# A change to a kernel

A Trainium2 kernel in raw Bass. Each change is traced through the code before it is run; then its result is given, and at the end why.

## The inputs

From the reference program:

~~~python
kernel_name = 'mk_conv_attn_hybrid_d2_conv_nhwc768_r4_b21587'
~~~

The reference program's inputs, by name, type and shape:

~~~text
x: float32 [16, 16, 16, 192]
L0_conv_W1: float32 [48, 192]
L0_conv_b1: float32 [48]
L0_conv_W2: float32 [192, 48]
L0_conv_b2: float32 [192]
L1_attn_Wq: float32 [192, 192]
L1_attn_bq: float32 [192]
L1_attn_Wk: float32 [192, 16]
L1_attn_bk: float32 [16]
L1_attn_Wv: float32 [192, 16]
L1_attn_bv: float32 [16]
L1_ffn_gate_w: float32 [8, 192]
L1_ffn_gate_bank: float32 [8, 192, 384]
L1_ffn_up_bank: float32 [8, 192, 384]
L1_ffn_down_bank: float32 [8, 384, 192]
~~~

## The kernel

This version passes the check below. Parts that the changes do not touch are left out, as marked.

~~~python
from contextlib import ExitStack
import concourse.bass as bass
from concourse import mybir
F32 = mybir.dt.float32
F32R = mybir.dt.float32r
I32 = mybir.dt.int32
ALU = mybir.AluOpType
ACT = mybir.ActivationFunctionType
AX = mybir.AxisListType
P = 128
IMAGES, SIDE, C = 16, 16, 192
SEQ = SIDE * SIDE
# ... lines 13 to 15 left out
CB = C - P
HEADS, HD = 12, 16
QW = C + 3 * HD
KC, VC = C, C + 2 * HD
EXPERTS, HID = 8, 384
TILES = TOKENS // P
QT = 4
QUADS = TILES // QT
HT, HR = 2, 4
LAG = 3
LAG_OUT = LAG + 1
RING = 2
# ... lines 28 to 32 left out
TILES_USED = 2 * TOKENS // P + EXPERTS - 1
TILES_MAX = -(-TILES_USED // XR) * XR
GC = C + CB
ROW = GC + 8
EARLY = (QUADS - 2) * QT
EPS = 1e-5
SCALE = HD ** -0.5
def quad(i, s):
    return RING * i + s
def turned(i, r):
    return i + r // RING, r % RING
def made(n):
    return n + 1 + RING
def freed(n):
    return n + 1
# ... lines 48 to 52 left out
def program(nc, x, xT, w1, w2, lowpass, wqkv, cos, sin, gate, wgu, down, tri, ident, iotas, ytab, out):
# ... lines 54 to 56 left out
    with ExitStack() as whole:
        def keep(name, shape, dt=F32):
            return whole.enter_context(nc.sbuf_tensor(name, shape, dt))
        wa_hi = keep("wa_hi", [P, EXPERTS, 2 * HID], F32R)
        wa_lo = keep("wa_lo", [P, EXPERTS, 2 * HID], F32R)
        wb_hi = keep("wb_hi", [P, EXPERTS, 2 * HID], F32R)
        wb_lo = keep("wb_lo", [P, EXPERTS, 2 * HID], F32R)
        wd = keep("wd", [P, EXPERTS, 3, 2, C], F32R)
# ... lines 65 to 68 left out
        xs = keep("xs", [P, TILES, C])
        shift, rstd = keep("shift", [P, TILES]), keep("rstd", [P, TILES])
        lg = keep("lg", [P, TILES, EXPERTS])
        wqa, wqb = keep("wqa", [P, QW]), keep("wqb", [CB + 1, QW])
        gate_w = keep("gate_w", [P, 6 * EXPERTS])
# ... lines 74 to 76 left out
        later = [(wqa[:], wqkv[0:P, :]), (wqb[:], wqkv[P:C + 1, :]), (gate_w[:], gate)] + tables
        down_in = whole.enter_context(nc.semaphore("down_in"))
        conv_phase(nc, xs, shift, rstd, x_tiles, xT, w1, w2, lowpass, wgu, wa_hi, wa_lo, wb_hi, wb_lo, ytab, eye, ident,
                   later, down, wd, down_in)
        scattered = [whole.enter_context(nc.semaphore(f"scattered{s}")) for s in range(SR)]
        with ExitStack() as middle:
            choice = [middle.enter_context(nc.sbuf_tensor(n, [P, TILES, EXPERTS], F32)) for n in ("pr", "m1", "m2", "both", "gates", "desc")]
            attention_phase(nc, xs, shift, rstd, eye, wqa, wqb, cos_t, sin_t, gate_w, rows, row_tiles, wd, down_in, lg, choice, iotas[1], out, wa_hi)
            routing_phase(nc, lg, choice, tri, iotas, row_tiles, idx_map, tile_exp, switch, out, scattered)
        expert_phase(nc, eye, rows, out, wa_hi, wa_lo, wb_hi, wb_lo, wd, idx_map, tile_exp, switch, scattered)
# ... lines 87 to 93 left out
    def sem(self, name):
        return self.stack.enter_context(self.nc.semaphore(f"{self.phase}_{name}"))
def conv_phase(nc, xs, shift, rstd, x_tiles, xT, w1, w2, lowpass, wgu, wa_hi, wa_lo, wb_hi, wb_lo, ytab, eye, ident,
               later, down, wd, down_in):
    with ExitStack() as stack:
        a = Scope(nc, stack, "conv")
        w1a, w1b = a.sb("w1a", [P, P]), a.sb("w1b", [CB + 1, P])
        w2s = a.sb("w2s", [P, C])
        lp = a.sb("lp", [P, 2, SEQ])
        y_bias = a.sb("y_bias", [P, 1])
        xta, xtb = a.sb("xta", [P, RING, QT * P]), a.sb("xtb", [CB + 1, RING, QT * P])
# ... lines 105 to 109 left out
        w2_hi, w2_lo = a.sb("w2_hi", [P, C], F32R), a.sb("w2_lo", [P, C], F32R)
        stage = a.sb("stage", [P, RING, 2, 2 * HID])
# ... lines 112 to 119 left out
        stage_in = [a.sem(f"stage_in{s}") for s in range(RING)]
# ... lines 121 to 123 left out
        gelu_done, abs_done, hi_done = a.sem("gelu_done"), a.sem("abs_done"), a.sem("hi_done")
# ... lines 125 to 128 left out
        const_hi_done, const_lo_done, lob_done = (a.sem(n) for n in ("const_hi_done", "const_lo_done", "lob_done"))
        g_lo_done, yt_lo_done = a.sem("g_lo_done"), a.sem("yt_lo_done")
        g_made, w2_filled, wide = a.sem("g_made"), a.sem("w2_filled"), a.sem("wide")
        pool_turn, dve_turn = a.sem("pool_turn"), a.sem("dve_turn")
        with nc.Block() as block:
            @block.sync
            def _(sp):
                sp.wait_ge(wide, 2)
                sp.dma_start(w1a[:, 0:DH], w1[0:P, :]).then_inc(w1_in, 16)
                sp.dma_start(w1b[:, 0:DH], w1[P:C + 1, :]).then_inc(w1_in, 16)
                def load(i, s):
                    q = quad(i, s)
                    sp.wait_ge(w1_done, freed(q))
                    sp.dma_start(xta[:, s, :], xT[0:P, bass.ts(q, QT * P)]).then_inc(xt_in[s], 16)
                    sp.dma_start(xtb[0:CB, s, :], xT[P:C, bass.ts(q, QT * P)]).then_inc(xt_in[s], 16)
                def load_rows(i, s):
                    at = bass.ts(quad(i, s), QT)
                    sp.dma_start(xs[:, at, :], x_tiles[:, at, :]).then_inc(x_in[s], 16)
                def load_weights(i, s):
                    q = quad(i, s)
# ... lines 149 to 156 stand in the diff
                sp.wait_ge(w2_filled, 1)
                sp.dma_start(w2s[0:DH + 1, :], w2).then_inc(consts_in, 16)
                sp.dma_start(w2s[DP:DP + DH + 1, :], w2).then_inc(consts_in, 16)
                sp.dma_start(y_bias[:], ytab).then_inc(consts_in, 16)
                sp.dma_start(eye[:], ident).then_inc(consts_in, 16)
                load_rows(0, 0)
                load_rows(0, 1)
                load_weights(0, 0)
                with sp.Fori(1, QUADS // RING) as i:
                    for s in range(RING):
                        load(i, s)
                        load_rows(i, s)
                        load_weights(*turned(i, s - 1))
                load_weights(QUADS // RING - 1, 1)
                for dst, src in later:
                    sp.dma_start(dst, src).then_inc(later_in, 16)
                for e in range(EXPERTS):
                    sp.dma_start(wd[:, e, :, 1, :].bitcast(F32),
                                 down[e].rearrange("(k p) c -> p k c", p=P)).then_inc(down_in, 16)
                sp.wait_ge(later_in, 16 * len(later))
            @block.tensor
            def _(pe):
# ... lines 179 to 183 left out
                def in_product(i, s):
                    q = quad(i, s)
                    pe.wait_ge(xt_in[s], 32 * i + 32)
                    pe.wait_ge(gelu_done, freed(q))
                    for t in range(QT):
                        at = ps_w1[:, s, t * P:(t + 1) * P]
                        nc.tensor.matmul(at, xta[:, s, bass.ts(t, P)], w1a[:], start=True, stop=False)
                        last = nc.tensor.matmul(at, xtb[:, s, bass.ts(t, P)], w1b[:], start=False, stop=True)
                    last.then_inc(w1_done, 1)
                def lowpass_product(i, s):
                    q = quad(i, s)
                    pe.wait_ge(g_lo_done, made(q))
                    pe.wait_ge(abs_done, freed(q))
# ... lines 197 to 202 left out
                def out_product(i, s):
                    q = quad(i, s)
                    pe.wait_ge(yt_lo_done, made(q))
                    pe.wait_ge(added, freed(q))
                    for m in range(2):
                        for h in range(2):
                            at = ps_c[:, s, m, h * C:(h + 1) * C]
                            both = yt_hl[:, s, m, bass.ts(h, P)]
# ... lines 211 to 217 left out
                with pe.Fori(1, QUADS // RING) as i:
# ... lines 219 to 224 left out
                last = QUADS // RING - 1
# ... lines 226 to 229 left out
            def _(act):
                act.sem_inc(gelu_done, RING)
                act.sem_inc(abs_done, RING)
                act.sem_inc(hi_done, RING)
                act.wait_ge(consts_in, 5 * 16)
                act.wait_ge(filled, 2)
                nc.scalar.activation(lp_hi[:], lp[:], ACT.Copy)
                nc.scalar.activation(w2_hi[:], w2s[:], ACT.Copy).then_inc(const_hi_done, 1)
                def gelu(i, s):
                    q = quad(i, s)
                    act.wait_ge(w1_done, made(q))
                    act.wait_ge(fft_done, freed(q))
                    act.wait_ge(g_lo_done, freed(q))
                    nc.scalar.activation(g[:, s].rearrange("p h m d -> p m h d")[:, :, :, 0:DH],
                                         ps_w1[:, s].rearrange("p (m h d) -> p m h d", m=2, h=2)[:, :, :, 0:DH],
                                         ACT.Gelu).then_inc(g_made, 1)
                    act.wait_ge(g_made, q + 1)
                    nc.scalar.activation(g_hi[:, s], g[:, s], ACT.Copy).then_inc(gelu_done, 1)
                def magnitude(i, s):
                    q = quad(i, s)
                    act.wait_ge(fft_done, made(q))
                    act.wait_ge(w2_done, freed(q))
                    act.wait_ge(yt_lo_done, freed(q))
                    nc.scalar.activation(yt[:, s, :], ps_f[:, s, 0:SEQ], ACT.Abs, bias=y_bias[:, 0:1])
                    for m in range(2):
                        b = slice(DP * m, DP * (m + 1))
# ... lines 256 to 264 stand in the diff
                split(0, 0)
                with act.Fori(1, QUADS // RING) as i:
                    gelu(i, 0)
                    magnitude(i - 1, 1)
                    split(i - 1, 1)
                    gelu(i, 1)
                    magnitude(i, 0)
                    split(i, 0)
                last = QUADS // RING - 1
                magnitude(last, 1)
                split(last, 1)
            @block.gpsimd
            def _(pool):
                pool.sem_inc(lo_done, RING)
                pool.sem_inc(pow_done, RING)
                pool.sem_inc(eps_done, RING)
                pool.sem_inc(mean_done, RING)
                pool.sem_inc(dev_done, RING)
                nc.gpsimd.memset(g[:], 0.0).then_inc(filled, 1)
                nc.gpsimd.memset(half[:], -0.5).then_inc(filled, 1)
                pool.wait_ge(filled, 2)
                def split(i, s):
                    q = quad(i, s)
                    pool.wait_ge(hi_done, made(q))
                    pool.sem_inc(pool_turn, 1)
                    nc.gpsimd.tensor_tensor(wa_lo[:, q, :], stage[:, s, 0], wa_hi[:, q, :].bitcast(F32),
                                            ALU.subtract).then_inc(lo_done, 1)
                def deviation(i, s):
                    row_deviation(nc, pool, quad(i, s), s, mv, vtmp, minus, half, shift, rstd, mv_done, eps_done,
                                  pow_done, mean_done, dev_done, pool_turn)
                split(0, 0)
                with pool.Fori(1, QUADS // RING) as i:
                    split(i - 1, 1)
                    deviation(i - 1, 0)
                    split(i, 0)
                    deviation(i - 1, 1)
                last = QUADS // RING - 1
                split(last, 1)
                deviation(last, 0)
                deviation(last, 1)
            @block.vector
            def _(dve):
                nc.vector.memset(w1a[:], 0.0).then_inc(wide, 1)
                nc.vector.memset(w1b[:], 0.0).then_inc(wide, 1)
                nc.vector.memset(xtb[CB:CB + 1, :, :], 1.0).then_inc(bias_row, 1)
# ... lines 310 to 313 left out
                dve.sem_inc(lob_done, RING)
                dve.sem_inc(stats_done, RING)
                dve.sem_inc(mv_done, RING)
                def finish(i, s):
                    q = quad(i, s)
                    dve.wait_ge(x_in[s], 16 * i + 16)
                    dve.wait_ge(w2_done, made(q))
                    for m in range(2):
                        at = xs[:, bass.ts(2 * q + m, 2), :]
                        ins = nc.vector.tensor_tensor(
                            at, ps_c[:, s, m, 0:2 * C].rearrange("p (h c) -> p h c", h=2), at, ALU.add)
                    ins.then_inc(added, 1)
                    row_statistics(nc, dve, q, s, xs, stats, mv, added, stats_done, mv_done, pow_done, mean_done, dve_turn)
                dve.wait_ge(const_hi_done, 1)
                nc.vector.tensor_tensor(lp_lo[:], lp[:], lp_hi[:].bitcast(F32), ALU.subtract)
                nc.vector.tensor_tensor(w2_lo[:], w2s[:], w2_hi[:].bitcast(F32),
                                        ALU.subtract).then_inc(const_lo_done, 1)
                def g_low(i, s):
                    q = quad(i, s)
                    dve.wait_ge(gelu_done, made(q))
                    dve.wait_ge(fft_done, freed(q))
                    nc.vector.tensor_tensor(g_lo[:, s], g[:, s], g_hi[:, s].bitcast(F32),
                                            ALU.subtract).then_inc(g_lo_done, 1)
                def yt_low(i, s):
                    q = quad(i, s)
                    dve.wait_ge(abs_done, made(q))
                    dve.wait_ge(w2_done, freed(q))
                    for m in range(2):
                        b, o = slice(DP * m, DP * (m + 1)), slice(DP * (1 - m), DP * (2 - m))
                        ins = nc.vector.tensor_tensor(yt_hl[o, s, m, :], yt[b, s], yt_hl[b, s, m, :].bitcast(F32),
                                                      ALU.subtract)
                    ins.then_inc(yt_lo_done, 1)
# ... lines 346 to 353 stand in the diff
                split(0, 0)
                with dve.Fori(1, QUADS // RING) as i:
                    g_low(i, 0)
                    yt_low(i - 1, 1)
                    finish(i - 1, 0)
                    split(i - 1, 1)
                    g_low(i, 1)
                    yt_low(i, 0)
                    finish(i - 1, 1)
                    split(i, 0)
                last = QUADS // RING - 1
                yt_low(last, 1)
                finish(last, 0)
                finish(last, 1)
                split(last, 1)
def row_statistics(nc, dve, q, s, xs, stats, mv, written, stats_done, mv_done, pow_done, mean_done, dve_turn):
    dve.wait_ge(written, made(q))
    dve.sem_inc(dve_turn, 1)
    for t in range(QT):
        ins = nc.vector.bn_stats(stats[:, s, t, :], xs[:, QT * q + t, :])
    ins.then_inc(stats_done, 1)
    dve.wait_ge(stats_done, made(q))
    dve.wait_ge(pow_done, freed(q))
    dve.wait_ge(mean_done, freed(q))
    dve.sem_inc(dve_turn, 1)
    for t in range(QT):
        ins = nc.vector.bn_aggr(mv[:, s, t, :], stats[:, s, t, :])
    ins.then_inc(mv_done, 1)
def row_deviation(nc, pool, q, s, mv, vtmp, minus, half, shift, rstd, mv_done, eps_done, pow_done, mean_done,
# ... lines 383 to 389 left out
    nc.gpsimd.tensor_tensor(rstd[:, bass.ts(q, QT)], vtmp[:, s, :], half[:, 0:1].broadcast_to([P, QT]),
# ... lines 391 to 394 left out
    nc.gpsimd.tensor_tensor(shift[:, bass.ts(q, QT)], minus[:, s, :], rstd[:, bass.ts(q, QT)],
                            ALU.mult).then_inc(dev_done, 1)
def normalise(nc, q, xs, shift, rstd, dst):
    for t in range(QT):
        at = QT * q + t
        ins = nc.vector.tensor_scalar(dst[:, t, :], xs[:, at, :], rstd[:, bass.ds(at, 1)],
                                      shift[:, bass.ds(at, 1)], ALU.mult, ALU.add)
    return ins
def normalise_on_scalar(nc, q, xs, shift, rstd, dst):
    for t in range(QT):
        at = QT * q + t
        ins = nc.scalar.activation(dst[:, t, :], xs[:, at, :], ACT.Identity, bias=shift[:, bass.ds(at, 1)],
                                   scale=rstd[:, bass.ds(at, 1)])
    return ins
def transposes(nc, src, eye, bank_a, bank_b):
    for t in range(QT):
        nc.tensor.transpose(bank_a[:, bass.ts(t, P)], src[:, t, 0:P], eye[:])
        ins = nc.tensor.transpose(bank_b[0:CB, bass.ts(t, P)], src[:, t, P:C], eye[:])
    return ins
def attention_phase(nc, xs, shift, rstd, eye, wqa, wqb, cos_t, sin_t, gate_w, rows, row_tiles, wd, down_in, lg, choice, desc_table, out, wa_hi):
    pr, desc = choice[0], choice[5]
    with ExitStack() as stack:
        a = Scope(nc, stack, "attn")
        xn, xr = a.sb("xn", [P, RING, QT, C]), a.sb("xr", [P, RING, QT, C])
        xa, xb = a.sb("xa", [P, RING, QT * P]), a.sb("xb", [CB + 1, RING, QT * P])
        ra = a.sb("ra", [P, 6 * P])
        qkv = a.sb("qkv", [P, RING, QT, QW])
# ... lines 422 to 424 left out
        score, diff = a.sb("score", [P, RING, QT * HEADS]), a.sb("diff", [P, RING, QT * HEADS])
        ex, den = a.sb("ex", [P, RING, QT * HEADS]), a.sb("den", [P, RING, QT * HEADS])
        rec, wt = a.sb("rec", [P, RING, QT * HEADS]), a.sb("wt", [P, RING, QT * HEADS])
        stats, mv = a.sb("stats", [P, RING, QT, 6]), a.sb("mv", [P, RING, QT, 2])
        vtmp, half = a.sb("vtmp", [P, RING, QT]), a.sb("half", [P, 1])
        minus = a.sb("minus", [P, RING, QT])
        zero = a.sb("zero", [P, ROW])
        ps_a, ps_b = a.ps("ps_a", [P, 512]), a.ps("ps_b", [CB, 512])
        ps_ra, ps_rb = a.ps("ps_ra", [P, 512]), a.ps("ps_rb", [P, 512])
        ps_q = a.ps("ps_q", [P, RING, 2, 512])
        ps_lg = slice(2 * QW, 2 * QW + QT * EXPERTS)
        stored, filled, bias_row = a.sem("stored"), a.sem("filled"), a.sem("bias_row")
        xn_done, tr_done, ev_done = a.sem("xn_done"), a.sem("tr_done"), a.sem("ev_done")
        qkv_done, cp_done, kk_done = a.sem("qkv_done"), a.sem("cp_done"), a.sem("kk_done")
        rope_step = a.sem("rope_step")
        prod_done, score_done, diff_done = a.sem("prod_done"), a.sem("score_done"), a.sem("diff_done")
        ex_done, den_done, rec_done, wt_done = a.sem("ex_done"), a.sem("den_done"), a.sem("rec_done"), a.sem("wt_done")
        pv_done, res_done = a.sem("pv_done"), a.sem("res_done")
        stats_done, mv_done = a.sem("stats_done"), a.sem("mv_done")
# ... lines 444 to 449 stand in the diff
        rows_out = [a.sem(f"rows_out{s}") for s in range(RING)]
        base_out = [a.sem(f"base_out{s}") for s in range(RING)]
        out_tiles = out[0:TOKENS, :].rearrange("(t p) c -> p t c", p=P)
        last = QUADS // RING - 1
        with nc.Block() as block:
            @block.sync
            def _(sp):
                for s in range(RING):
                    sp.sem_inc(rows_out[s], 32)
                sp.dma_start(desc[:], desc_table).then_inc(desc_in, 16)
                sp.wait_ge(filled, 2)
                sp.dma_start(rows[TOKENS:TOKENS + P, :], zero[:]).then_inc(stored, 16)
                def store(i, s):
                    q = quad(i, s)
                    sp.wait_ge(xr_done, made(q))
                    sp.dma_start(row_tiles[:, bass.ts(q, QT), 0:C], xr[:, s]).then_inc(rows_out[s], 16)
                    sp.dma_start(row_tiles[:, bass.ts(q, QT), C:GC], xr[:, s, :, P:C]).then_inc(rows_out[s], 16)
                    sp.wait_ge(res_done, made(q))
                    sp.dma_start(out_tiles[:, bass.ts(q, QT), :], xs[:, bass.ts(q, QT), :]).then_inc(base_out[s], 16)
                with sp.Fori(0, QUADS // RING) as i:
                    for s in range(RING):
                        store(i, s)
                sp.wait_ge(stored, 16)
                for s in range(RING):
                    sp.wait_ge(rows_out[s], 32 * (QUADS // RING + 1))
                    sp.wait_ge(base_out[s], 16 * (QUADS // RING))
            @block.tensor
            def _(pe):
                pe.sem_inc(tr_done, RING)
                pe.sem_inc(rtr_done, RING)
                pe.sem_inc(qkv_done, RING)
                def keep_busy(bank, n):
                    for _ in range(n):
                        nc.tensor.matmul(bank[:, 0:HID], wa_hi[:, 0, 0:P], wa_hi[:, 0, 0:HID], start=True, stop=True)
                def turn(i, s):
                    q = quad(i, s)
                    pe.wait_ge(xn_done, made(q))
                    pe.wait_ge(ev_done, q + RING)
                    transposes(nc, xn[:, s], eye, ps_a, ps_b).then_inc(tr_done, 1)
# ... lines 489 to 526 stand in the diff
            def _(act):
                act.sem_inc(ev_done, RING)
                act.sem_inc(xr_done, RING)
                act.sem_inc(rev_done, RING)
                act.sem_inc(cp_done, RING)
                act.sem_inc(ex_done, RING)
                def out_of_psum(i, s):
                    q = quad(i, s)
                    act.wait_ge(tr_done, made(q))
                    act.wait_ge(qkv_done, freed(q))
                    nc.scalar.activation(xa[:, s, :], ps_a[:], ACT.Copy)
                    nc.scalar.activation(xb[0:CB, s, :], ps_b[:], ACT.Copy).then_inc(ev_done, 1)
                def route_out_of_psum(i, s):
                    q = quad(i, s)
# ... lines 541 to 559 stand in the diff
                    nc.scalar.activation(ex[:, s], diff[:, s], ACT.Exp, scale=SCALE).then_inc(ex_done, 1)
                def split(e):
                    nc.scalar.activation(wd[:, e, :, 0, :], wd[:, e, :, 1, :].bitcast(F32), ACT.Copy).then_inc(hi_done, 1)
                def norm_route(i, s):
                    q = quad(i, s)
                    act.wait_ge(rows_out[s], 32 * i + 32)
                    act.wait_ge(rtr_done, freed(q))
                    act.wait_ge(dev_done, made(q))
                    normalise_on_scalar(nc, q, xs, shift, rstd, xr[:, s]).then_inc(xr_done, 1)
                out_of_psum(0, 0)
                act.wait_ge(down_in, 16 * EXPERTS)
# ... lines 571 to 590 stand in the diff
                    pool.sem_inc(c, RING)
                nc.gpsimd.memset(zero[:], 0.0).then_inc(filled, 1)
                nc.gpsimd.memset(half[:], -0.5).then_inc(filled, 1)
                pool.wait_ge(filled, 2)
                nc.gpsimd.memset(xb[CB:CB + 1, :, :], 1.0).then_inc(bias_row, 1)
                pool.wait_ge(bias_row, 1)
                def rotate_key(i, s):
                    q = quad(i, s)
                    pool.wait_ge(cp_done, made(q))
                    pool.wait_ge(prod_done, freed(q))
                    pool.sem_inc(pool_turn, 1)
                    nc.gpsimd.tensor_tensor(ka[:], qkv[:, s, :, KC:KC + 24], cos_t[:], ALU.mult)
                    nc.gpsimd.tensor_tensor(kb[:], qkv[:, s, :, KC + 8:KC + 32], sin_t[:], ALU.mult).then_inc(rope_step, 1)
                    pool.wait_ge(rope_step, 3 * q + 1)
                    nc.gpsimd.tensor_tensor(kr[:], ka[:], kb[:], ALU.add).then_inc(rope_step, 1)
                    pool.wait_ge(rope_step, 3 * q + 2)
                    nc.gpsimd.tensor_tensor(kc[:], kr[:, :, 0:HD], cos_t[:, :, 0:HD], ALU.mult)
                    nc.gpsimd.tensor_tensor(kd[:], kr[:, :, 8:8 + HD], sin_t[:, :, 0:HD], ALU.mult).then_inc(rope_step, 1)
                    pool.wait_ge(rope_step, 3 * q + 3)
                    nc.gpsimd.tensor_tensor(kk[:, s], kc[:], kd[:], ALU.subtract).then_inc(kk_done, 1)
                def split(e):
                    pool.wait_ge(hi_done, e + 1)
                    pool.sem_inc(pool_turn, 1)
                    low = wd[:, e, :, 1, :]
                    nc.gpsimd.tensor_tensor(low, low.bitcast(F32), wd[:, e, :, 0, :].bitcast(F32), ALU.subtract)
                def weigh_value(i, s):
                    q = quad(i, s)
                    pool.wait_ge(wt_done, made(q))
                    pool.sem_inc(pool_turn, 1)
                    w = wt[:, s].rearrange("p (t h) -> p t h", t=QT)
                    for h in range(2):
                        t = slice(2 * h, 2 * h + 2)
                        ins = nc.gpsimd.tensor_tensor(qkv[:, s, t, 0:C].rearrange("p t (h d) -> p t h d", h=HEADS),
                                                      bcast(w[:, t, :], 3, HD),
                                                      bcast(qkv[:, s, t, VC:VC + HD], 2, HEADS), ALU.mult)
                    ins.then_inc(pv_done, 1)
                def deviation(i, s):
                    row_deviation(nc, pool, quad(i, s), s, mv, vtmp, minus, half, shift, rstd, mv_done, eps_done,
                                  pow_done, mean_done, dev_done, pool_turn)
                for e in range(EXPERTS - 3):
                    split(e)
                rotate_key(0, 0)
# ... lines 633 to 640 stand in the diff
                deviation(last, 1)
            @block.vector
            def _(dve):
                for c in (xn_done, prod_done, score_done, diff_done, den_done, rec_done, wt_done, res_done,
                          stats_done, mv_done):
                    dve.sem_inc(c, RING)
                def norm(i, s):
                    q = quad(i, s)
                    dve.wait_ge(tr_done, freed(q))
                    normalise(nc, q, xs, shift, rstd, xn[:, s]).then_inc(xn_done, 1)
                def scores(i, s):
                    q = quad(i, s)
                    dve.wait_ge(kk_done, made(q))
                    for h in range(2):
                        t = slice(2 * h, 2 * h + 2)
                        ins = nc.vector.tensor_tensor(
                            prod[:, t], qkv[:, s, t, 0:C].rearrange("p t (h d) -> p t h d", h=HEADS),
                            bcast(kk[:, s, t, :], 2, HEADS), ALU.mult)
                    ins.then_inc(prod_done, 1)
                    dve.wait_ge(prod_done, made(q))
# ... lines 661 to 663 left out
                    nc.vector.tensor_tensor(diff[:, s], score[:, s], score[:, s], ALU.subtract).then_inc(diff_done, 1)
                def weights(i, s):
                    q = quad(i, s)
# ... lines 667 to 671 left out
                    dve.wait_ge(pv_done, freed(q))
                    nc.vector.tensor_tensor(wt[:, s], den[:, s], rec[:, s], ALU.mult).then_inc(wt_done, 1)
                def residual(i, s):
                    q = quad(i, s)
                    dve.wait_ge(pv_done, made(q))
                    at = xs[:, bass.ts(q, QT), :]
                    nc.vector.tensor_tensor(at, at, qkv[:, s, :, 0:C], ALU.add).then_inc(res_done, 1)
                    row_statistics(nc, dve, q, s, xs, stats, mv, res_done, stats_done, mv_done, pow_done, mean_done, dve_turn)
# ... lines 680 to 682 left out
                    norm(1, n)
                    scores(0, n)
                    if n:
                        residual(0, n - 1)
                    weights(0, n)
                with dve.Fori(1, last) as i:
                    for s in range(RING):
                        norm(i + 1, s)
                        scores(i, s)
                        residual(i - 1 + s, 1 - s)
                        weights(i, s)
                for s in range(RING):
                    scores(last, s)
                    residual(last - 1 + s, 1 - s)
                    weights(last, s)
                residual(last, 1)
                steps = [0]
                def then(ins):
                    ins.then_inc(early_chain, 1)
# ... lines 702 to 708 stand in the diff
                work.append(free[:, 2 * n:2 * n + 12 * EARLY].rearrange("p (k t) -> p k t", k=12))
                choose_experts(nc, dve, then, lg, choice, work, slice(0, EARLY), early_less, early_ex, early_chosen, early_gates)
def choose_experts(nc, dve, then, lg, choice, work, at, diff_done, ex_done, chosen, gates_done):
    pr, m1, m2, both, gates, desc = choice
    tmp, tmp2, red = work
    tt2, ts = nc.vector.tensor_tensor, nc.vector.tensor_scalar
    def reduce(dst, src, op):
        then(nc.vector.tensor_reduce(dst, src, AX.X, op))
    def over(ap):
        return bcast(ap, 2, EXPERTS)
    mx, sm, rs, p1, f1, p2, f2, dn, rd, g1, g2 = (red[:, k, :] for k in range(11))
    reduce(mx, lg[:, at], ALU.max)
    tt2(lg[:, at], lg[:, at], over(mx), ALU.subtract).then_inc(diff_done, 1)
    dve.wait_ge(ex_done, 1)
    reduce(sm, pr[:, at], ALU.add)
    then(nc.vector.reciprocal(rs, sm))
    then(tt2(pr[:, at], pr[:, at], over(rs), ALU.mult))
    reduce(p1, pr[:, at], ALU.max)
    then(tt2(tmp[:], pr[:, at], over(p1), ALU.is_equal))
# ... lines 728 to 730 left out
    then(nc.vector.scalar_tensor_tensor(out=tmp[:], in0=m1[:, at], scalar=-2.0, in1=pr[:, at],
# ... lines 732 to 739 left out
    then(ts(dn, dn, 1e-8, None, ALU.add))
# ... lines 741 to 746 left out
def routing_phase(nc, lg, choice, tri, iotas, row_tiles, idx_map, tile_exp, switch, out, scattered):
    E, T = EXPERTS, TILES
    pr, m1, m2, both, gates, desc = choice
    with ExitStack() as stack:
        a = Scope(nc, stack, "route")
        trit = a.sb("trit", [P, P])
        ones, zero = a.sb("ones", [P, P]), a.sb("zero", [P, C])
# ... lines 754 to 759 left out
        base = lg
# ... lines 761 to 780 left out
        with nc.Block() as block:
# ... lines 782 to 799 left out
            def _(act):
                act.wait_ge(diff_done, 1)
                nc.scalar.activation(pr[:, EARLY:T], lg[:, EARLY:T], ACT.Exp).then_inc(ex_done, 1)
                act.wait_ge(consts_in, 16 * len(consts))
                def token_at(i, s):
                    q = HR * i + s
                    act.wait_ge(hot_done, q + 1)
                    for k in range(2):
                        for t in range(HT):
                            ins = nc.scalar.activation(hot_a[:, s, k, t, :], hot_j[:, s, k, t, :], ACT.Copy,
                                                       scale=idp[:, k, bass.ds(HT * q + t, 1)])
                    ins.then_inc(hot_a_done, 1)
# ... lines 812 to 815 left out
            def _(pe):
# ... lines 817 to 823 left out
                for q in range(TILES // HT):
                    s = q % HR
                    pe.wait_ge(hot_a_done, q + 1)
                    for k in range(2):
                        for t in range(HT):
                            ins = nc.tensor.matmul(ps_m[:, 0:TILES_MAX], hot_b[:, s, k, t, :], hot_a[:, s, k, t, :],
                                                   start=(q + k + t == 0), stop=(q + k + t == TILES // HT - 1 + HT))
                    ins.then_inc(map_done, 1)
            @block.vector
            def _(dve):
                count = [0]
                def then(ins):
                    ins.then_inc(chain, 1)
                    count[0] += 1
                    dve.wait_ge(chain, count[0])
                tt2, ts = nc.vector.tensor_tensor, nc.vector.tensor_scalar
                def reduce(dst, src, op):
                    then(nc.vector.tensor_reduce(dst, src, AX.X, op))
                choose_experts(nc, dve, then, lg, choice, [v[:, EARLY:T] for v in (tmp, tmp2)] + [red[:, :, EARLY:T]],
                               slice(EARLY, T), diff_done, ex_done, chosen, gates_done)
# ... lines 844 to 849 left out
                then(ts(ce[:], inc[:, :, T - 1], float(P - 1), None, ALU.add))
                tt2(tot[:], inc[:], tot[:], ALU.subtract)
                then(nc.vector.tensor_copy(cei[:], ce[:]))
                then(ts(cei[:], cei[:], 7, None, ALU.arith_shift_right))
                then(nc.vector.tensor_copy(ce[:], cei[:]))
                then(nc.vector.tensor_tensor_scan(cum[:], ones[:, 0:E], ce[:], 0.0, ALU.mult, ALU.add))
                then(tt2(start[:], cum[:], ce[:], ALU.subtract))
# ... lines 857 to 865 left out
                ts(keyi[:, 0], posi[:], 7, None, ALU.arith_shift_right)
                then(ts(keyi[:, 1], posi[:], P - 1, None, ALU.bitwise_and))
                then(nc.vector.tensor_copy(keyb[:], keyi[:]))
                def hot(i, s):
                    q = HR * i + s
                    dve.wait_ge(map_done, q + 1)
                    keys = keyb[:, :, :, bass.ts(q, HT)]
# ... lines 873 to 880 left out
                ts(tile_exp[:], e_j[:], float(E - 1), None, ALU.min)
                tt2(e_d[:, 1:TILES_MAX], e_j[:, 1:TILES_MAX], e_j[:, 0:TILES_MAX - 1], ALU.not_equal)
                then(nc.vector.memset(e_d[:, 0:1], 0.0))
                ts(switch[:], e_d[:], 16.0, None, ALU.mult)
                dve.wait_ge(map_done, TILES // HT + HR)
                then(nc.vector.tensor_copy(slot_v[:], ps_m[:, 0:TILES_MAX]))
                ts(slot_t[:], slot_v[:], 0.0, no_row[:, 0:1], ALU.is_equal, ALU.mult)
# ... lines 888 to 890 left out
def expert_phase(nc, eye, rows, out, wa_hi, wa_lo, wb_hi, wb_lo, wd, idx_map, tile_exp, switch, scattered):
    with ExitStack() as stack:
# ... lines 893 to 898 left out
        yy, y = a.sb("yy", [P, RING, 2, C]), a.sb("y", [P, YR, C])
# ... lines 900 to 912 left out
        with nc.Block() as block:
            @block.gpsimd
            def _(pool):
                def gather(j):
                    slot = j % XR
                    nc.gpsimd.indirect_dma_start(
                        xt[:, slot, :], None, rows.ap(),
                        bass.IndirectOffsetOnAxis(ap=idx_map[:, j, 0:1], axis=0)).then_inc(gathered[slot], 16)
                def scatter(j):
                    pool.wait_ge(y_done, made(j))
                    pool.wait_ge(clear, j + 1)
                    nc.gpsimd.indirect_dma_start(
                        out, bass.IndirectOffsetOnAxis(ap=idx_map[:, j, 1:2], axis=0),
# ... lines 926 to 935 left out
            def _(pe):
                for c in (xt_done, gate_done, up_done, ht_done, y_mm):
                    pe.sem_inc(c, RING)
                def expert(i, r):
                    return pe.value_load(tile_exp[0:1, bass.ds(XR * i + r, 1)]) % EXPERTS
# ... lines 941 to 945 left out
                def product(r, e, dst, col, done):
                    s = r % RING
                    at = dst[:, s, 0:HID]
                    w = bass.ds(col, HID)
# ... lines 950 to 953 left out
                    nc.tensor.matmul(at, hb, wb_hi[:, e, w], start=False, stop=False)
                    nc.tensor.matmul(at, hb, wb_lo[:, e, w], start=False, stop=True).then_inc(done, 1)
                def turn_h(i, r):
# ... lines 957 to 959 left out
                    for k in range(3):
                        ins = nc.tensor.transpose(ps_h[:, bass.ts(k, P)], hid[:, s, bass.ts(k, P)], eye[:])
                    ins.then_inc(ht_done, 1)
                def down_product(r, e):
                    s = r % RING
                    both, first = ps_y[:, s, 0:2 * C], ps_y[:, s, 0:C]
                    for k in range(3):
                        hi, lo = h_hi[:, s, bass.ts(k, P)], h_lo[:, s, bass.ts(k, P)]
                        halves = wd[:, bass.ds(e, 1), k].rearrange("p e h c -> p (e h c)")
                        high = wd[:, bass.ds(e, 1), k, 0].rearrange("p e c -> p (e c)")
                        if k == 2:
                            nc.tensor.matmul(first, lo, high, start=False, stop=False)
                        ins = nc.tensor.matmul(both, hi, halves, start=(k == 0), stop=(k == 2))
                        if k < 2:
                            nc.tensor.matmul(first, lo, high, start=False, stop=False)
                    ins.then_inc(y_mm, 1)
# ... lines 976 to 994 left out
                def keep_busy(n):
                    for _ in range(n):
                        nc.tensor.matmul(ps_g[:, 0, 0:HID], wa_hi[:, 0, 0:P], wa_hi[:, 0, 0:HID], start=True, stop=True)
                keep_busy(11)
                turn_x(0, 0)
                keep_busy(4)
# ... lines 1001 to 1016 left out
            def _(act):
                for c in (x_hi_done, silu_done, h_hi_done, weighed):
                    act.sem_inc(c, RING)
                def x_high(i, r):
                    j, s = XR * i + r, r % RING
                    act.wait_ge(xt_done, made(j))
                    nc.scalar.activation(x_hi[:, s, :], ps_x[:, 0:2 * P], ACT.Copy).then_inc(x_hi_done, 1)
# ... lines 1024 to 1027 left out
                def h_high(i, r):
                    j, s = XR * i + r, r % RING
                    act.wait_ge(ht_done, made(j))
                    nc.scalar.activation(h_hi[:, s, :], ps_h[:, 0:HID], ACT.Copy).then_inc(h_hi_done, 1)
                def weigh(i, r):
                    j, slot, s = XR * i + r, r % XR, r % RING
                    e = act.value_load(tile_exp[0:1, bass.ds(j, 1)]) % EXPERTS
                    act.wait_ge(y_mm, made(j))
                    nc.scalar.activation(yy[:, s].rearrange("p h c -> p (h c)"), ps_y[:, s, 0:2 * C], ACT.Copy,
                                         scale=xt[:, slot, bass.ds(GC + e, 1)]).then_inc(weighed, 1)
# ... lines 1038 to 1065 left out
            def _(dve):
# ... lines 1067 to 1074 left out
                def x_low(i, r):
                    j, s = XR * i + r, r % RING
                    dve.wait_ge(x_hi_done, made(j))
                    nc.vector.tensor_tensor(x_lo[:, s, :], ps_x[:, 0:P], x_hi[:, s, 0:P].bitcast(F32),
                                            ALU.subtract).then_inc(x_lo_done, 1)
                    b = x_hi[CB:P, s, P:2 * P]
                    nc.vector.tensor_tensor(b, ps_x[CB:P, P:2 * P], b.bitcast(F32), ALU.subtract).then_inc(x_lob_done, 1)
# ... lines 1082 to 1086 left out
                def h_low(i, r):
                    j, s = XR * i + r, r % RING
                    dve.wait_ge(h_hi_done, made(j))
                    nc.vector.tensor_tensor(h_lo[:, s, :], ps_h[:, 0:HID], h_hi[:, s, :].bitcast(F32),
                                            ALU.subtract).then_inc(h_lo_done, 1)
# ... lines 1092 to 1140 left out
def kernel(**inputs):
# ... lines 1142 to 1147 left out
    x = get["x"].reshape(TOKENS, C)
# ... lines 1149 to 1160 left out
    iotas = [
        rep(np.arange(P)),
        rep(np.tile(EXPERTS - np.arange(EXPERTS), TILES)),
        rep(np.tile((np.arange(TILES) > 0), EXPERTS)),
# ... lines 1165 to 1174 left out
    gate_w = get["L1_ffn_gate_w"].T
    none, blank = np.zeros((CB, EXPERTS), f), np.zeros((P, EXPERTS), f)
    arrays = {
# ... lines 1178 to 1185 left out
        "gate": np.concatenate([gate_w[0:P], blank,
                                rows(gate_w[P:C], none), rows(none, gate_w[0:CB]),
                                blank, gate_w[CB:C]], 1),
        "wgu": np.ascontiguousarray(np.concatenate([get["L1_ffn_gate_bank"], get["L1_ffn_up_bank"]], 2).transpose(1, 0, 2)),
# ... lines 1190 to 1198 left out
    out = nc.dram_tensor("out_0", (TOKENS + PADS * P, C), mb.dt.float32, kind="ExternalOutput").ap()
# ... lines 1200 to 1203 left out
~~~

## The check

Each version is built for the chip and then run in the instruction-level simulator with its race detector on. The run must end, and the outputs must be finite and agree with the reference within bounds. A version can fail by a data race, a semaphore race, a deadlock, NaN or inf, wrong values, a read of memory that it has not written, or a refusal by the build. The simulator fills memory that was never written with NaN and refuses most reads of bytes that still belong to an earlier tile.

## Change 1, to the kernel above

~~~diff
--- before.py
+++ after.py
@@ -149,8 +149,7 @@
                     sp.wait_ge(lo_done, freed(q))
                     sp.wait_ge(lob_done, freed(q))
                     sp.dma_start(stage[:, s, 0], wgu[0:P, q, :]).then_inc(stage_in[s], 16)
-                    for k in range(2):
-                        sp.dma_start(stage[k * CB:(k + 1) * CB, s, 1], wgu[P:C, q, :]).then_inc(stage_in[s], 16)
+                    sp.dma_start(stage[0:CB, s, 1], wgu[P:C, q, :]).then_inc(stage_in[s], 16)
                 load(0, 0)
                 load(0, 1)
                 sp.dma_start(lp[:], lowpass.rearrange("(h p) s -> p h s", p=P)).then_inc(consts_in, 16)
@@ -256,9 +255,11 @@
                         ins = nc.scalar.activation(yt_hl[b, s, m, :], ps_f[b, s, 0:SEQ], ACT.Abs, bias=y_bias[b, 0:1])
                     ins.then_inc(abs_done, 1)
                 def split(i, s):
-                    act.wait_ge(stage_in[s], 48 * i + 48)
+                    act.wait_ge(stage_in[s], 32 * i + 32)
                     nc.scalar.activation(wa_hi[:, quad(i, s), :], stage[:, s, 0], ACT.Copy)
-                    nc.scalar.activation(wb_hi[:, quad(i, s), :], stage[:, s, 1], ACT.Copy).then_inc(hi_done, 1)
+                    for k in range(2):
+                        ins = nc.scalar.activation(wb_hi[k * CB:(k + 1) * CB, quad(i, s), :], stage[0:CB, s, 1], ACT.Copy)
+                    ins.then_inc(hi_done, 1)
                 gelu(0, 0)
                 gelu(0, 1)
                 magnitude(0, 0)
@@ -346,8 +347,10 @@
                 def split(i, s):
                     q = quad(i, s)
                     dve.wait_ge(hi_done, made(q))
-                    nc.vector.tensor_tensor(wb_lo[:, q, :], stage[:, s, 1], wb_hi[:, q, :].bitcast(F32),
-                                            ALU.subtract).then_inc(lob_done, 1)
+                    for k in range(2):
+                        ins = nc.vector.tensor_tensor(wb_lo[k * CB:(k + 1) * CB, q, :], stage[0:CB, s, 1],
+                                                      wb_hi[0:CB, q, :].bitcast(F32), ALU.subtract)
+                    ins.then_inc(lob_done, 1)
                 g_low(0, 0)
                 g_low(0, 1)
                 yt_low(0, 0)
@@ -444,6 +447,7 @@
         eps_done, pow_done, mean_done = (a.sem(n) for n in ("eps_done", "pow_done", "mean_done"))
         dev_done = a.sem("dev_done")
         hi_done, pool_turn, dve_turn = a.sem("hi_done"), a.sem("pool_turn"), a.sem("dve_turn")
+        lg_mm, lg_out = a.sem("lg_mm"), a.sem("lg_out")
         desc_in, early_chain = a.sem("desc_in"), a.sem("early_chain")
         early_less, early_ex, early_chosen, early_gates = (a.sem(n) for n in ("early_less", "early_ex", "early_chosen", "early_gates"))
         xr_done, rtr_done, rev_done = a.sem("xr_done"), a.sem("rtr_done"), a.sem("rev_done")
@@ -489,38 +493,44 @@
                 def turn_route(i, s):
                     q = quad(i, s)
                     pe.wait_ge(rev_done, q + RING)
-                    keep_busy(ps_ra, 5)
+                    if q + LAG >= QUADS:
+                        keep_busy(ps_ra, 5)
+                    if q:
+                        pe.wait_ge(lg_out, q)
                     pe.wait_ge(xr_done, made(q))
                     flat = xr[:, s].rearrange("p t c -> p (t c)")
                     for k in range(6):
                         bank = ps_ra[:, bass.ts(k, P)] if k < 4 else ps_rb[:, bass.ts(k - 4, P)]
                         ins = nc.tensor.transpose(bank, flat[:, bass.ts(k, P)], eye[:])
                     ins.then_inc(rtr_done, 1)
-                def products(i, s, project=True, route=True):
+                def project(i, s):
                     q = quad(i, s)
                     pe.wait_ge(cp_done, freed(q))
-                    if project:
-                        keep_busy(ps_q[:, s, 0], 5)
-                        pe.wait_ge(ev_done, made(q))
-                        for t in range(QT):
-                            at = ps_q[:, s, t // 2, (t % 2) * QW:(t % 2 + 1) * QW]
-                            nc.tensor.matmul(at, xa[:, s, bass.ts(t, P)], wqa[:], start=True, stop=False)
-                            ins = nc.tensor.matmul(at, xb[:, s, bass.ts(t, P)], wqb[:], start=False, stop=True)
-                    if route:
-                        pe.wait_ge(rev_done, made(q - LAG_OUT))
-                        for h in range(2):
-                            pair = ps_q[:, s, 0, bass.ds(ps_lg.start + 2 * h * EXPERTS, 2 * EXPERTS)]
-                            for k in range(3):
-                                ins = nc.tensor.matmul(pair, ra[:, bass.ts(3 * h + k, P)], gate_w[:, bass.ts(k, 2 * EXPERTS)],
-                                                       start=(k == 0), stop=(k == 2))
+                    keep_busy(ps_q[:, s, 0], 5)
+                    pe.wait_ge(ev_done, made(q))
+                    for t in range(QT):
+                        at = ps_q[:, s, t // 2, (t % 2) * QW:(t % 2 + 1) * QW]
+                        nc.tensor.matmul(at, xa[:, s, bass.ts(t, P)], wqa[:], start=True, stop=False)
+                        ins = nc.tensor.matmul(at, xb[:, s, bass.ts(t, P)], wqb[:], start=False, stop=True)
                     ins.then_inc(qkv_done, 1)
+                def logits(q):
+                    pe.wait_ge(rev_done, made(q))
+                    for h in range(2):
+                        pair = ps_rb[:, bass.ds(2 * P + 2 * h * EXPERTS, 2 * EXPERTS)]
+                        for k in range(3):
+                            ins = nc.tensor.matmul(pair, ra[:, bass.ts(3 * h + k, P)], gate_w[:, bass.ts(k, 2 * EXPERTS)],
+                                                   start=(k == 0), stop=(k == 2))
+                    ins.then_inc(lg_mm, 1)
                 keep_busy(ps_ra, 8)
                 turn(0, 0)
                 pe.wait_ge(bias_row, 1)
                 for n in range(QUADS + LAG_OUT):
-                    products(*turned(0, n), project=n < QUADS, route=n >= LAG_OUT)
+                    if n < QUADS:
+                        project(*turned(0, n))
                     if n + 1 < QUADS:
                         turn(*turned(0, n + 1))
+                    if n >= LAG_OUT:
+                        logits(n - LAG_OUT)
                     if 0 <= n - LAG < QUADS:
                         turn_route(*turned(0, n - LAG))
             @block.scalar
@@ -541,19 +551,20 @@
                     act.wait_ge(rtr_done, made(q))
                     nc.scalar.activation(ra[:, 0:4 * P], ps_ra[:], ACT.Copy)
                     nc.scalar.activation(ra[:, 4 * P:6 * P], ps_rb[:, 0:2 * P], ACT.Copy).then_inc(rev_done, 1)
-                def copy_products(i, s, project=True, route=True):
+                def copy_products(i, s):
                     q = quad(i, s)
                     act.wait_ge(qkv_done, made(q))
-                    if project:
-                        act.wait_ge(prod_done, freed(q))
-                        act.wait_ge(res_done, freed(q))
-                        for h in range(2):
-                            ins = nc.scalar.activation(qkv[:, s, 2 * h:2 * h + 2, :],
-                                                       ps_q[:, s, h, 0:2 * QW].rearrange("p (t c) -> p t c", t=2), ACT.Copy)
-                    if route:
-                        ins = nc.scalar.activation(lg[:, bass.ts(q - LAG_OUT, QT), :],
-                                                   ps_q[:, s, 0, ps_lg].rearrange("p (t e) -> p t e", t=QT), ACT.Copy)
+                    act.wait_ge(prod_done, freed(q))
+                    act.wait_ge(res_done, freed(q))
+                    for h in range(2):
+                        ins = nc.scalar.activation(qkv[:, s, 2 * h:2 * h + 2, :],
+                                                   ps_q[:, s, h, 0:2 * QW].rearrange("p (t c) -> p t c", t=2), ACT.Copy)
                     ins.then_inc(cp_done, 1)
+                def copy_logits(q):
+                    act.wait_ge(lg_mm, q + 1)
+                    nc.scalar.activation(lg[:, bass.ts(q, QT), :],
+                                         ps_rb[:, bass.ds(2 * P, QT * EXPERTS)].rearrange("p (t e) -> p t e", t=QT),
+                                         ACT.Copy).then_inc(lg_out, 1)
                 def exponential(i, s):
                     q = quad(i, s)
                     act.wait_ge(diff_done, made(q))
@@ -571,20 +582,23 @@
                 for e in range(EXPERTS):
                     split(e)
                 for n in range(QUADS + LAG_OUT):
-                    copy_products(*turned(0, n), project=n < QUADS, route=n >= LAG_OUT)
+                    if n < QUADS:
+                        copy_products(*turned(0, n))
                     if LAG <= n < QUADS:
                         norm_route(*turned(0, n - LAG))
+                    if n >= LAG_OUT:
+                        copy_logits(n - LAG_OUT)
                     if n + 1 < QUADS:
                         out_of_psum(*turned(0, n + 1))
+                    if n == EARLY // QT + LAG_OUT - 1:
+                        act.wait_ge(early_less, 1)
+                        nc.scalar.activation(pr[:, 0:EARLY], lg[:, 0:EARLY], ACT.Exp).then_inc(early_ex, 1)
                     if 0 <= n - LAG < QUADS:
                         route_out_of_psum(*turned(0, n - LAG))
                     if n < QUADS:
                         exponential(*turned(0, n))
                     if QUADS - 1 <= n < QUADS + RING:
                         norm_route(*turned(0, n - RING))
-                    if n == EARLY // QT + LAG_OUT - 1:
-                        act.wait_ge(early_less, 1)
-                        nc.scalar.activation(pr[:, 0:EARLY], lg[:, 0:EARLY], ACT.Exp).then_inc(early_ex, 1)
             @block.gpsimd
             def _(pool):
                 for c in (pow_done, eps_done, mean_done, dev_done, kk_done, pv_done):
@@ -633,8 +647,10 @@
                 for n in range(QUADS):
                     if n + 1 < QUADS:
                         rotate_key(*turned(0, n + 1))
+                    if n == QUADS - 1:
+                        deviation(*turned(0, n - 1))
                     weigh_value(*turned(0, n))
-                    if n:
+                    if 0 < n < QUADS - 1:
                         deviation(*turned(0, n - 1))
                     if n < 3:
                         split(EXPERTS - 3 + n)
@@ -702,7 +718,7 @@
                     steps[0] += 1
                     dve.wait_ge(early_chain, steps[0])
                 dve.wait_ge(desc_in, 16)
-                dve.wait_ge(cp_done, made(EARLY // QT + LAG_OUT - 1))
+                dve.wait_ge(lg_out, EARLY // QT)
                 n = EARLY * EXPERTS
                 free = prod[:].rearrange("p t h d -> p (t h d)")
                 work = [free[:, k * n:k * n + n].rearrange("p (t e) -> p t e", e=EXPERTS) for k in range(2)]
~~~

### Trace

1. The hunks, in order.
- H1: SP loads `stage[0:CB, s, 1]` once; `stage_in[s]` gets two DMAs per trip, not three.
- H2: ACT `split` waits for `32 * i + 32` and writes both halves of `wb_hi` from `stage[0:CB, s, 1]`; `hi_done`.
- H3: DVE `split` writes both halves of `wb_lo` from partitions 0:64; `lob_done`.
- H4: new semaphores `lg_mm`, `lg_out`.
- H5: PE `turn_route` makes its `keep_busy` conditional and gains a `lg_out` wait; `products` becomes `project` and `logits`; logits move from `ps_q` to `ps_rb[:, 256:288]`.
- H6: ACT `copy_products` loses the logits; new `copy_logits`.
- H7: ACT loop reordered; the early `Exp` moves up.
- H8: Pool runs `deviation(QUADS-2)` before the last `weigh_value`.
- H9: DVE waits on `lg_out`, not `cp_done`.

Constants: TOKENS = 16·256 = 4096, TILES 32, QUADS 8, LAG 3, LAG_OUT 4, EARLY 24, `EARLY // QT` 6, CB 64, made(q) = q+3.

2. H1/H2 counts. Slot s receives 32 per trip: 32 at i=0, 128 at i=3, matching `32 * i + 32`. Can trip i+1 fill the count of trip i? Its load waits `lo_done` and `lob_done` at `freed(q)`, which follow `hi_done` of the earlier quad, so no.

3. H2/H3 operands. Output partitions 64:128 take input from 0:64; the two DVE inputs both start at partition 0. The Trainium skill, "VectorE: DVE Perf Modes", states that the back end compares the start partitions of the SBUF inputs and refuses a mismatch; these match. ACT now writes from quadrant 0 into quadrant 2; the Trainium skill does not say whether that is refused, so a small build risk stays. The old halves were identical copies, so values are unchanged. Nothing reads `stage[64:128, s, 1]` any longer. `hi_done` rides on the second copy of an in-order ACT queue and precedes the DVE read of `wb_hi[0:CB]`.

4. H5, bank `ps_rb`. PE order at step n: project(n), turn(n+1), logits(n-4), turn_route(n-3). logits(q) waits `rev_done >= q+3`, the ACT copy of `ps_rb[:, 0:256]` for quad q, so its write does not collide with that read. turn_route(q) waits `lg_out >= q`, meaning copy_logits(q-1) has finished. Then logits(q) follows turn_route(q) on PE, so copy_logits(q-1) is done before logits(q) overwrites the columns. copy_logits(q) waits `lg_mm >= q+1`. `start=(k == 0)` clears only written-bits; h=0 finishes its three matmuls before h=1 starts, so both sums hold. Columns 256:288 lie inside 512.

5. `ra` reuse. route_out_of_psum(q+1) overwrites `ra` after `rtr_done >= made(q+1)`, and ACT has already run copy_logits(q), which waited on logits(q). Closed by `act.wait_ge(lg_mm, q + 1)`. `keep_busy(ps_ra, 5)` for q = 5, 6, 7 stands behind `rev_done >= q + RING`, the copy of quad q-1.

6. Removed increments. `qkv_done` and `cp_done` now stop at 2+8 = 10. The largest printed waits are `made(7)` = 10. The old wait `cp_done >= made(9)` = 12 is replaced by H9, and `lg_out >= 6` is met by copy_logits(5) at n = 9.

7. Progress between PE and ACT in the middle, n = 5. ACT: copy_products(5), norm_route(2), copy_logits(1), out_of_psum(6), route_out_of_psum(2), exponential(5). copy_logits(1) needs logits(1), which follows turn(6). turn(6) waits `ev_done >= 8`, out_of_psum(5) from n = 4, and `xn_done >= 9`. DVE norm(6) comes after weights(3) and needs only `tr_done >= 7`. logits(1) needs route_out_of_psum(1) from n = 4. All precede; the trip advances. At n = 4, norm(5) follows weights(2) by the printed prologue pattern, and exponential(2) is long issued.

8. The tail on ACT. norm_route runs for q = 0..4 at n = 3..7, and by `QUADS - 1 <= n < QUADS + RING` for q = 5, 6, 7 at the end of n = 7, 8, 9. At n = 9 the order is now: copy_logits(5), `act.wait_ge(early_less, 1)`, Exp, route_out_of_psum(6), norm_route(7). Does `early_less` depend on anything later in ACT's stream? DVE raises it in `choose_experts` after residual(7), `desc_in` and `lg_out >= 6`. residual(7) needs `pv_done >= 10`, weigh_value(7), weights(7), exponential(7) at n = 7. copy_logits(5) needs logits(5), which needs route_out_of_psum(5) at n = 8. Nothing comes from after the wait. Afterwards: route_out_of_psum(6) needs turn_route(6), with `xr_done >= 9` from n = 8 and `lg_out >= 6`; both met. turn_route(7) needs `lg_out >= 7` and `xr_done >= 10`; ACT issues norm_route(7) at n = 9, copy_logits(6) at n = 10. No cycle.

9. Data around the moved Exp. It reads `lg[:, 0:24]` after `early_less`; later copy_logits(6), (7) write `lg[:, 24:32]`, disjoint from DVE's `lg[:, at]`. The DVE read of `lg[0:24]` follows `lg_out >= 6`, covering quads 0..5. The work area is `prod`, DVE's own; the dropped `cp_done` wait guarded only `lg`.

10. H8 progress. At n = 7 Pool runs deviation(6), weigh_value(7), then the trailing `deviation(last, 1)` for quad 7. deviation(6) needs the statistics of residual(6), which needs `pv_done >= 9`, weigh_value(6) at n = 6. DVE tail: scores(7), residual(6), weights(7), residual(7). Each quad 0..7 still gets one deviation, in rising order, so `dev_done` counts keep their meaning.

11. H8 and semaphores. `pool_turn` and `dve_turn` are incremented on the sequencers; no printed line waits on them, and the body of `row_deviation` is left out. The total number of increments is unchanged. `vtmp`, `minus` slot 0 for quad 6 and slot 1 for quad 7 are distinct. deviation(6) now directly follows deviation(5) across the loop boundary; these also use different slots.

12. New semaphores. `lg_mm` is raised only by PE and `lg_out` only by ACT, one per quad in order, with no preload; waits use q+1, q and 6 accordingly. Two extra semaphores against the 256 on the core, of which some are reserved, is small, though the total cannot be formed from the printed lines. `ps_lg` is now unused.

13. One removed order: `ps_q[:, s, 0]` no longer has a reader at columns 480:512, and `project` still waits `cp_done >= freed(q)` before `keep_busy`. At phase end logits(7) is read by copy_logits(7) at n = 11, the final ACT instruction, under `lg_mm >= 8`.

14. Weighing. No race, cycle or miscount follows from the printed lines. The riskiest new access is the sharing of bank `ps_rb` between the route transposes and the logits, closed by `pe.wait_ge(lg_out, q)` and `pe.wait_ge(rev_done, made(q))`. Residual risks are the partition-shifted ACT copy at build time and the unseen `row_deviation` lines. The version is expected to pass.

Verdict before the run: it passes the check (chance of passing: 80 in 100).

### Result

The version passed the check.

## Why change 1 passed

A near version failed with a data race:

~~~text
PsumBankConflict: PSUM bank conflict (core 0): PE WRITE(attn_ps_q) and the earlier Activation READ(attn_ps_q) both use PSUM bank 6, partitions 0-31, and nothing orders them: the earlier instruction is Activation instruction #111 and engine PE is only synchronized with Activation instructions through #108.
Prior Instruction I-1424 : ACT Activation wait:S[attn_lg_mm]>=1 out=[dt.float32@lg_set:[[256, 128], [1, 32]]] in=[dt.float32@attn_ps_q_set+1504:[[2048, 128], [1, 32]], 0, 1, 0] func=ActivationFunctionType.Copy  update:S[attn_lg_out]++1
[cut]
~~~

From that version to this one:

~~~diff
--- before.py
+++ after.py
@@ -496,4 +496,6 @@
                     if q + LAG >= QUADS:
                         keep_busy(ps_ra, 5)
+                    if q:
+                        pe.wait_ge(lg_out, q)
                     pe.wait_ge(xr_done, made(q))
                     flat = xr[:, s].rearrange("p t c -> p (t c)")
@@ -514,8 +516,6 @@
                 def logits(q):
                     pe.wait_ge(rev_done, made(q))
-                    if q >= RING:
-                        pe.wait_ge(lg_out, q - 1)
                     for h in range(2):
-                        pair = ps_q[:, 1 - q % RING, 0, bass.ds(ps_lg.start + 2 * h * EXPERTS, 2 * EXPERTS)]
+                        pair = ps_rb[:, bass.ds(2 * P + 2 * h * EXPERTS, 2 * EXPERTS)]
                         for k in range(3):
                             ins = nc.tensor.matmul(pair, ra[:, bass.ts(3 * h + k, P)], gate_w[:, bass.ts(k, 2 * EXPERTS)],
@@ -564,5 +564,5 @@
                     act.wait_ge(lg_mm, q + 1)
                     nc.scalar.activation(lg[:, bass.ts(q, QT), :],
-                                         ps_q[:, 1 - q % RING, 0, ps_lg].rearrange("p (t e) -> p t e", t=QT),
+                                         ps_rb[:, bass.ds(2 * P, QT * EXPERTS)].rearrange("p (t e) -> p t e", t=QT),
                                          ACT.Copy).then_inc(lg_out, 1)
                 def exponential(i, s):
@@ -587,8 +587,8 @@
                     if LAG <= n < QUADS:
                         norm_route(*turned(0, n - LAG))
+                    if n >= LAG_OUT:
+                        copy_logits(n - LAG_OUT)
                     if n + 1 < QUADS:
                         out_of_psum(*turned(0, n + 1))
-                    if n >= LAG_OUT:
-                        copy_logits(n - LAG_OUT)
                     if n == EARLY // QT + LAG_OUT - 1:
                         act.wait_ge(early_less, 1)
~~~

The pass rests on where the logits sit in PSUM and what orders each TensorE write to that bank. The Trainium skill, "PSUM — Partial Sum Buffer", states that two engines on one bank and quadrant collide even at different columns.

The near version put the logits in `ps_q[:, 1 - q % RING, 0, ps_lg]`. The message's offset 1504 is 1024 + 480: slot 1, half 0, which is quad 0 (`attn_lg_mm>=1`). `project` also writes that bank. The printed part of the message names no PE instruction, but its numbers fix it as `keep_busy(ps_q[:, s, 0], 5)` in project(5), the next write to slot 1. In that version ACT runs norm_route(1), the two copies of out_of_psum(5), then copy_logits(0), which is #111. So #108 is the end of norm_route(1), which PE awaited in turn_route(1); the matmuls behind the `ev_done` wait would be synchronized through #110. The only wait that `project` puts before it is `cp_done >= freed(5)` = 6, copy_products(3), which ACT issues before copy_logits(0). The `lg_out` wait stood in `logits`, first in logits(2), which PE issues after project(5). In the original kernel the logits copy carried the `cp_done` increment, which gave the order.

This version uses `ps_rb[:, 256:288]`, whose printed PE writers are turn_route and logits. `pe.wait_ge(lg_out, q)` holds the transposes of quad q until copy_logits(q-1) ends. `pe.wait_ge(rev_done, made(q))` holds logits(q) until ACT has copied `ps_rb[:, 0:2 * P]`. ACT reads only after `lg_mm` or `rtr_done`. The version without the `lg_out` wait is not run.

The trace in hindsight. Step 4 decided it: it named both waits that order `ps_rb`. One detail is false: step 7 places norm(5) after weights(2) by the prologue pattern, but both stand in the printed `dve.Fori(1, last)` loop at i = 1; the order it gives is right. The build doubt of step 3, the ACT copy from partitions 0:64 into 64:128, is settled for the build; the chip is not run. Step 1 took TOKENS = 4096 as `IMAGES` times `SEQ`, its line being left out. Steps 8 and 10 rested on the unprinted waits of `weights` and `row_deviation`; step 11 said that body is left out. The pass settles those and the semaphore count of step 12.

To carry over. When a matmul result moves into spare columns of a PSUM bank and its evacuation gets its own semaphore, list every TensorE write to that bank, warm-up matmuls and transposes included. Each one that follows the evacuation and shares its quadrant must be ordered after it, for example by standing behind a wait on the increment of that evacuation, since disjoint columns give no protection.
